# A change to a kernel

A Trainium2 kernel in raw Bass. Each change is traced through the code before it is run; then its result is given, and at the end why.

## The inputs

From the reference program:

~~~python
kernel_name = 'mk_perceiver_d1_seqx_r4_c18f9a'
~~~

The reference program's inputs, by name, type and shape:

~~~text
x: float32 [32, 64, 256]
ctx_1024: float32 [32, 1601, 256]
L0_xattn_W_Q: float32 [256, 256]
L0_xattn_b_Q: float32 [256]
L0_xattn_W_K: float32 [256, 256]
L0_xattn_b_K: float32 [256]
L0_xattn_W_V: float32 [256, 256]
L0_xattn_b_V: float32 [256]
L0_xattn_W_O: float32 [256, 256]
L0_xattn_b_O: float32 [256]
L0_attn_Win: float32 [256, 1024]
L0_attn_bin: float32 [1024]
L0_attn_Wx: float32 [512, 48]
L0_attn_bx: float32 [48]
L0_attn_Wdt: float32 [16, 512]
L0_attn_bdt: float32 [512]
L0_attn_A_log: float32 [512, 16]
L0_attn_Dp: float32 [512]
L0_attn_Wout: float32 [512, 256]
L0_attn_bout: float32 [256]
L0_ffn_router_w: float32 [8, 256]
L0_ffn_router_b: float32 [8]
L0_ffn_w1: float32 [8, 1024, 256]
L0_ffn_b1: float32 [8, 1024]
L0_ffn_w2: float32 [8, 256, 1024]
L0_ffn_b2: float32 [8, 256]
~~~

## The kernel

This version passes the check below. Parts that the changes do not touch are left out, as marked.

~~~python
import concourse.bass as bass
from concourse import mybir
from contextlib import ExitStack
F32 = mybir.dt.float32
F32R = mybir.dt.float32r
ACT = mybir.ActivationFunctionType
ALU = mybir.AluOpType
AX = mybir.AxisListType.X
P = 128
BATCH, LATENTS, DIM = 32, 64, 256
KEYS = 1601
TOK = BATCH * LATENTS
TT = TOK // P
KD = DIM // P
HEADS, HD = 16, 16
HPM = P // HD
GROUPS, HPG = HEADS // 4, 4
# ... lines 18 to 27 left out
BANK = 512
EPS = 1e-5
INNER, STATE, RANK = 512, 16, 16
KI = INNER // P
EXPERTS, FF = 8, 1024
KF = FF // P
TILES = [(s, min(P, KEYS - s)) for s in range(0, KEYS, P)]
CHUNK_TILES = [[0, 1, 2], [3, 4, 5], [6, 7, 8], [9, 10, 11, 12]]
CHUNKS = [(tiles[0] * P, min(KEYS, (tiles[-1] + 1) * P) - tiles[0] * P) for tiles in CHUNK_TILES]
LONGEST = 450
# ... lines 38 to 43 stand in the diff
    return n + n % 2
def column_tiles(v):
    return v.rearrange("(m p) -> p m", p=P)
LN_GROUPS = TOK // BANK
GT = TT // LN_GROUPS
def nothing(engine, g):
# ... lines 50 to 56 stand in the diff
        mean_var = ctx.enter_context(nc.sbuf_tensor(f"{tag}_mean_var", [P, TT, 2], F32))
        rstd = ctx.enter_context(nc.sbuf_tensor(f"{tag}_rstd", [P, TT], F32))
        banks = [ctx.enter_context(nc.psum_tensor(f"{tag}_T{i}", [P, BANK], F32)) for i in range(TURNED)]
        stats_ready = ctx.enter_context(nc.semaphore(f"{tag}_stats_ready"))
        var_ready = ctx.enter_context(nc.semaphore(f"{tag}_var_ready"))
# ... lines 62 to 65 left out
        copied = ctx.enter_context(nc.semaphore(f"{tag}_copied"))
        block = ctx.enter_context(nc.Block())
        if sp_start is not None:
            @block.sync
            def _(sp):
                sp_start(sp)
        if pool_start is not None:
            @block.gpsimd
            def _(pool):
                pool_start(pool)
        @block.vector
        def _(dve):
# ... lines 78 to 86 left out
            def normalize(g):
                part = rstd[:, g * GT:(g + 1) * GT]
# ... lines 89 to 91 left out
                for t in range(g * GT, (g + 1) * GT):
                    nc.vector.tensor_scalar(xn[:, t, :], x_tok[:, t, :], mean_var[:, t, 0:1], rstd[:, t:t + 1],
                                            ALU.subtract, ALU.mult).then_inc(normed, 1)
            for g in range(LN_GROUPS):
# ... lines 96 to 101 stand in the diff
                pe.wait_ge(normed, (g + 1) * GT)
                for k in range(KD):
                    n = g * KD + k
                    if n >= TURNED:
                        pe.wait_ge(copied, n + 1 - TURNED)
# ... lines 107 to 123 left out
        def _(act):
# ... lines 125 to 127 left out
            def copy(g):
                for k in range(KD):
                    n = g * KD + k
                    act.wait_ge(transposed, n + 1)
                    if by_steps:
                        first = g * (BANK // LATENTS)
# ... lines 134 to 136 left out
                    else:
                        nc.scalar.copy(xn_T[:, k, g * BANK:(g + 1) * BANK], banks[n % TURNED][:, :]).then_inc(copied, 1)
            for g in range(LN_GROUPS):
                act_before(act, g)
# ... lines 141 to 184 stand in the diff
            pool.wait_ge(mask_made, 1)
            nc.gpsimd.affine_select(out=tile_mask[:, :], in_=tile_mask[:, :], compare_op=ALU.is_ge,
# ... lines 187 to 190 left out
                                    fill=0.0, base=HD - 1, pattern=[[HD, HPM]], channel_multiplier=-1) \
                .then_inc(mask_made, 1)
# ... lines 193 to 232 stand in the diff
def values_unit(*tiles):
    return [("v", tiles)]
def maxima(c, first, last):
# ... lines 236 to 252 left out
UNITS = [unit for tiles, before, after in PAIRS_OF_TILES for unit in sum(before, []) + after]
# ... lines 254 to 260 left out
for tiles, before, after in PAIRS_OF_TILES:
# ... lines 262 to 270 left out
COPIED_KINDS = ("v",)
CREDIT = 2
STORE_CREDIT = 16
def attention(nc, d, s, batches=BATCH):
    with ExitStack() as ctx:
        def sb(name, shape, dt=F32):
            return ctx.enter_context(nc.sbuf_tensor(name, shape, dt))
        def sem(name):
            return ctx.enter_context(nc.semaphore(name))
# ... lines 280 to 293 left out
        probs = [sb(f"probs{i}", [P, HEADS * LATENTS]) for i in range(2)]
        mixed = [sb(f"mixed{i}", [P, 4 * LATENTS]) for i in range(2)]
# ... lines 296 to 302 stand in the diff
        unit_evacuated = sem("unit_evacuated")
        unit_copied = sem("unit_copied")
# ... lines 305 to 314 left out
        block = ctx.enter_context(nc.Block())
        NC = len(CHUNKS)
        def wait_evacuated(engine, b, u):
            copied = UNITS[u][0] in COPIED_KINDS
            of_engine = [i for i in range(NU) if (UNITS[i][0] in COPIED_KINDS) == copied]
            engine.wait_ge(unit_copied if copied else unit_evacuated, b * len(of_engine) + of_engine.index(u) + 1)
# ... lines 321 to 333 stand in the diff
        def _(pool):
            def mask_queries(b, par, tokens):
                if not isinstance(b, int) or b >= 1:
# ... lines 337 to 345 left out
                shape = [P, KD, HPG, LATENTS]
# ... lines 347 to 366 left out
            for b in range(1, batches):
                prepare(b, b % 2, more=b + 1 < batches)
        @block.vector
# ... lines 370 to 376 stand in the diff
                    .then_inc(hi_split, 1)
            def unit(b, par, u):
# ... lines 379 to 399 left out
                else:
                    shape = [P, 4, P]
# ... lines 402 to 572 left out
def attention_memory(nc, ctx):
    def sb(name, shape, dt=F32):
        return ctx.enter_context(nc.sbuf_tensor(name, shape, dt))
    s = Names()
    s.queries, s.head_mask, s.bk = sb("queries", [P, KD, TOK]), sb("head_mask", [P, HPG]), sb("bk", [P, KD])
    s.one = sb("one", [P, 1])
    s.wk_hi, s.wk_lo = sb("wk_hi", [P, KD, DIM], F32R), sb("wk_lo", [P, KD, DIM], F32R)
# ... lines 580 to 585 stand in the diff
        def sb(name, shape, dt=F32):
            return ctx.enter_context(nc.sbuf_tensor(name, shape, dt))
        def sem(name):
            return ctx.enter_context(nc.semaphore(name))
        G = HEADS // 4
# ... lines 591 to 594 left out
        mixed = sb("mixed_b", [P, BATCH, G, LATENTS])
# ... lines 596 to 598 left out
        wo = sb("wo", [P, G, DIM])
        bv = sb("bv", [P, G])
        bo = sb("bo", [P, DIM])
# ... lines 602 to 608 stand in the diff
        projected, added, bias_added = sem("o_projected"), sem("o_added"), sem("o_bias_added")
        NCH = TOK // BANK
        def sp_start(sp):
            sp.dma_start(inverse[:, :], d.mixed.rearrange("b (j i) n -> b j i n", i=32)[:, :, HD, :]
                         .rearrange("b j n -> (b j) n")).then_inc(sums_loaded, 16)
# ... lines 614 to 620 stand in the diff
            for g in range(G):
                part = mixed_T[:, g, c * BANK:(c + 1) * BANK]
                nc.scalar.activation(part, part, ACT.Identity, bias=bv[:, g:g + 1]).then_inc(biased, 1)
        def act_start(act):
            act.dma_start(bo[:, :], d.b_O.rearrange("(a n) -> a n", a=1).to_broadcast([P, DIM])).then_inc(loaded, 16)
            act.wait_ge(cleared, 2)
            for j in range(4):
                rows = slice(32 * j, 32 * j + HD)
                act.dma_start(wo[rows, :, :], d.W_O.rearrange("(g c e) n -> c e g n", c=4, e=HD)[j]) \
                    .then_inc(loaded, 16)
                act.dma_start(bv[rows, :], d.b_V.rearrange("(g c e) -> c e g", c=4, e=HD)[j],
                              allow_slow_non_contiguous=True).then_inc(loaded, 16)
# ... lines 633 to 639 left out
        def pool_start(pool):
            clear_ssm_weights(nc, pool, s)
            nc.gpsimd.memset(wo[:, :, :], 0.0).then_inc(cleared, 1)
            nc.gpsimd.memset(bv[:, :], 0.0).then_inc(cleared, 1)
            nc.gpsimd.memset(row_of[:, :, :], 0.0).then_inc(row_of_made, 1)
            pool.wait_ge(row_of_made, 1)
            nc.gpsimd.affine_select(out=row_of[:, :, :], in_=row_of[:, :, :], compare_op=ALU.not_equal, fill=1.0,
                                    base=0, pattern=[[-1, P], [0, 32]], channel_multiplier=1) \
                .then_inc(row_of_made, 1)
            pool.wait_ge(loaded, 16 * 9)
            nc.gpsimd.tensor_tensor(s.x_tok[:, :, :], s.x_tok[:, :, :],
                                    bo[:, :].rearrange("p (a n) -> p a n", a=1).to_broadcast([P, TT, DIM]), ALU.add) \
                .then_inc(bias_added, 1)
# ... lines 653 to 671 left out
        def pe_before(pe, c):
            if c == 0:
# ... lines 674 to 676 left out
                pe.wait_ge(loaded, 16 * 9)
            if c + 1 < NCH:
# ... lines 679 to 685 stand in the diff
                    mixed_T[:, :, t * P:(t + 1) * P].rearrange("p g (b l) -> p b g l", l=LATENTS),
                    mixed[:, PAIR * t:PAIR * (t + 1), :, :],
                    spread[t % SPREAD_RING][:, :, :].rearrange("p b (g l) -> p b g l", l=LATENTS), ALU.mult) \
                    .then_inc(divided, 1)
        def dve_before(dve, c):
            if c == 0:
                dve.wait_ge(sums_loaded, 16)
                nc.vector.reciprocal(inverse[:, :], inverse[:, :]).then_inc(inverted, 1)
                divide(dve, 0)
            if c + 1 < NCH:
                divide(dve, c + 1)
            dve.wait_ge(bias_added, 1)
            for t in range(CT * c, CT * (c + 1)):
                dve.wait_ge(projected, t + 1)
                nc.vector.tensor_tensor(s.x_tok[:, t, :], s.x_tok[:, t, :], outs[t % OUTS_RING][:, 0:DIM], ALU.add) \
                    .then_inc(added, 1)
            dve.wait_ge(added, CT * (c + 1))
# ... lines 703 to 708 left out
    def sb(name, shape):
        return ctx.enter_context(nc.sbuf_tensor(name, shape, F32))
# ... lines 711 to 735 left out
def ssm_projections(nc, d, s, xn_T):
    with ExitStack() as ctx:
        def sb(name, shape, dt=F32):
            return ctx.enter_context(nc.sbuf_tensor(name, shape, dt))
        def sem(name):
            return ctx.enter_context(nc.semaphore(name))
        BANKS, RING, ZRING = 8, 6, 4
# ... lines 743 to 748 left out
        banks = [ctx.enter_context(nc.psum_tensor(f"s_bank{i}", [P, BANK], F32)) for i in range(BANKS)]
# ... lines 750 to 756 left out
        block = ctx.enter_context(nc.Block())
# ... lines 758 to 778 left out
        def _(pool):
            for n in range(TT):
                pool.wait_ge(rounded, n + 1)
                nc.gpsimd.tensor_tensor(lost[n % RING][:, :], s.steps[:, n, 0, :], lost[n % RING][:, :],
                                        ALU.subtract).then_inc(lost_ready, 1)
# ... lines 784 to 899 left out
STEPS = LATENTS
TILE_STEPS = P // BATCH
NQ = P // BATCH
NG = STATE // NQ
def of_steps(d):
    return d.results[0:4 * TOK, :].rearrange("(r a) n -> r (a n)", a=4)
def ssm_scan(nc, d, s):
    with ExitStack() as ctx:
        def sb(name, shape, dt=F32):
# ... lines 909 to 922 stand in the diff
        z = [sb(f"zg{i}", [P, KI, P]) for i in range(2)]
        a_rep = s.a_rep
# ... lines 925 to 939 stand in the diff
        block = ctx.enter_context(nc.Block())
        @block.sync
        def _(sp):
# ... lines 943 to 947 left out
            for t in range(STEPS):
                if t >= LOADS:
                    sp.wait_ge(added, 2 * (t - LOADS) + 2)
                rows = of_steps(d)[t * BATCH:(t + 1) * BATCH, :]
                for q in range(NQ):
                    sp.dma_start(steps_in[t % LOADS][BATCH * q:BATCH * (q + 1), :, :].rearrange("p i n -> p (i n)"),
                                 rows).then_inc(steps_loaded[t % LOADS], 16)
                if t == 0:
# ... lines 956 to 965 stand in the diff
                    sp.dma_start(s.bout[:, :], d.bout.rearrange("(a n) -> a n", a=1).to_broadcast([P, DIM])) \
# ... lines 967 to 984 left out
        def _(pool):
            pool.wait_ge(a_made, NG)
            for t in range(1, STEPS):
                pool.wait_ge(steps_loaded[t % LOADS], 16 * NQ * (t // LOADS + 1))
                for i in range(2):
# ... lines 990 to 998 stand in the diff
            for g in range(NG):
# ... lines 1000 to 1006 stand in the diff
                act.wait_ge(added, 2 * t + i + 1)
                if t >= HS:
                    act.wait_ge(steps_summed, (t - HS) // TILE_STEPS + 1)
                nc.scalar.copy(h[t % HS][:, 2 * i:2 * i + 2, :], state[i][:, :, :]).then_inc(h_copied, 1)
# ... lines 1011 to 1020 left out
        def _(dve):
            for g in range(NG):
# ... lines 1023 to 1048 stand in the diff
                dve.wait_ge(h_copied, 2 * (t - 1) + i + 1)
                nc.vector.tensor_tensor(state[i][:, :, :], decay[u % DS][:, :, :], state[i][:, :, :], ALU.mult) \
                    .then_inc(kept_done, 1)
            def copy_steps(n):
                dve.wait_ge(steps_summed, n + 1)
                if n >= 2:
                    dve.wait_ge(y_summed, n - 1)
                nc.vector.tensor_copy(part[n % 2][:, :], y_steps[n % 2][:, :]).then_inc(steps_copied, 1)
# ... lines 1057 to 1083 stand in the diff
            gate(TT - 2)
            gate(TT - 1)
        @block.tensor
        def _(pe):
# ... lines 1088 to 1093 left out
            def add(t, i):
                if t == 0:
                    pe.wait_ge(a_made, NG)
                else:
# ... lines 1098 to 1107 stand in the diff
            def sum_states(n, g):
                if g == 0:
                    pe.wait_ge(c_diag_done, TILE_STEPS * (n + 1))
# ... lines 1111 to 1113 left out
                for i in range(TILE_STEPS):
                    t = n * TILE_STEPS + i
                    last = nc.tensor.matmul(y_steps[n % 2][BATCH * i:BATCH * (i + 1), :], c_diag[t % CS][:, g, :],
                                            h[t % HS][:, g, :], start=(g == 0), stop=(g == NG - 1),
                                            skip_group_check=True)
# ... lines 1119 to 1131 stand in the diff
            pe.wait_ge(skip_made, KI)
            for t in range(STEPS):
                add(t, 0)
                add(t, 1)
                n, step = divmod(t, TILE_STEPS)
# ... lines 1137 to 1150 left out
def ssm_output(nc, d, s, xn, xn_T, logits_bank):
    with ExitStack() as ctx:
        RING = 3
        banks = [ctx.enter_context(nc.psum_tensor(f"out_bank{i}", [P, BANK], F32)) for i in range(RING)]
        rw = ctx.enter_context(nc.sbuf_tensor("rw", [P, KD, EXPERTS], F32))
        rw_loaded = ctx.enter_context(nc.semaphore("rw_loaded"))
        projected = ctx.enter_context(nc.semaphore("out_projected"))
        added = ctx.enter_context(nc.semaphore("out_added"))
        bias_added = ctx.enter_context(nc.semaphore("out_bias_added"))
        def sp_start(sp):
            sp.dma_start(rw[:, :, :], d.router_w_T.rearrange("(k p) e -> p k e", p=P)).then_inc(rw_loaded, 16)
        def pool_start(pool):
            for t in range(TT):
                nc.gpsimd.tensor_tensor(s.x_tok[:, t, :], s.x_tok[:, t, :], s.bout[:, :], ALU.add) \
                    .then_inc(bias_added, 1)
# ... lines 1166 to 1173 left out
        def pe_after(pe, g):
            pe.wait_ge(rw_loaded, 16)
            for t in range(g * GT, (g + 1) * GT):
                for k in range(KD):
                    nc.tensor.matmul(logits_bank[:, t * EXPERTS:(t + 1) * EXPERTS], xn_T[:, k, t * P:(t + 1) * P],
                                     rw[:, k, :], start=(k == 0), stop=(k == KD - 1))
        def dve_before(dve, g):
            for t in range(g * GT, (g + 1) * GT):
                dve.wait_ge(bias_added, t + 1)
                dve.wait_ge(projected, t + 1)
                nc.vector.tensor_tensor(s.x_tok[:, t, :], s.x_tok[:, t, :], banks[t % RING][:, 0:DIM], ALU.add) \
                    .then_inc(added, 1)
            dve.wait_ge(added, (g + 1) * GT)
# ... lines 1187 to 1190 left out
ST = SLOTS // P
# ... lines 1192 to 1196 left out
        def sb(name, shape, dt=F32):
            return ctx.enter_context(nc.sbuf_tensor(name, shape, dt))
        def sem(name):
            return ctx.enter_context(nc.semaphore(name))
# ... lines 1201 to 1211 left out
        before = sb("before", [P, TT, E, E])
# ... lines 1213 to 1242 left out
        loaded = sem("r_loaded")
# ... lines 1244 to 1247 left out
        step = sem("r_step")
# ... lines 1249 to 1252 left out
        block = ctx.enter_context(nc.Block())
        @block.sync
        def _(sp):
            sp.dma_start(rb[:, :], d.router_b.rearrange("(a e) -> a e", a=1).to_broadcast([P, E])).then_inc(loaded, 16)
            for i in range(2):
                sp.dma_start(d.rows[0:2 * TOK, :].rearrange("(t i p) n -> p t i n", p=P, i=2)[:, :, i, :], xn[:, :, :]) \
                    .then_inc(rows_stored, 16)
            sp.wait_ge(zeros_made, 1)
            sp.dma_start(d.rows[2 * TOK:2 * TOK + P, :], zeros[:, :]).then_inc(rows_stored, 16)
            sp.dma_start(s.b1_all[:, :, :], d.b1_T.rearrange("e p k -> p e k")).then_inc(s.biases_loaded, 16)
            sp.dma_start(s.b2_all[:, :, :], d.b2.rearrange("(a e) n -> a e n", a=1).to_broadcast([P, EXPERTS, DIM])) \
                .then_inc(s.biases_loaded, 16)
            sp.wait_ge(blocks_known, 1)
            load_weights(sp, d, s, 0, 0)
            sp.wait_ge(rows_stored, 48)
# ... lines 1268 to 1307 left out
        def _(act):
            act.wait_ge(shifted, 1)
            nc.scalar.activation(coef[:, :, :], coef[:, :, :], ACT.Exp).then_inc(exped, 1)
# ... lines 1311 to 1407 left out
        def sb(name, shape, dt=F32):
            return ctx.enter_context(nc.sbuf_tensor(name, shape, dt))
        def sem(name):
            return ctx.enter_context(nc.semaphore(name))
# ... lines 1412 to 1419 left out
        rows = [sb(f"rows{i}", [P, ST, DIM]) for i in range(2)]
# ... lines 1421 to 1439 left out
        down_done, y_done = sem("down_done"), sem("y_done2")
        block = ctx.enter_context(nc.Block())
# ... lines 1442 to 1445 left out
        def _(sp):
            def load(j, par, more):
                if isinstance(j, int) and j == 0:
                    return
                at_least(sp, w1_split, j - 1)
                at_least(sp, w2_split, j - 1)
                load_weights(sp, d, s, j, par)
            each_block(sp, load)
# ... lines 1454 to 1596 left out
            turn(0, 0)
            each_block(pe, compute)
# ... lines 1599 to 1607 stand in the diff
        def _(sp):
# ... lines 1609 to 1626 stand in the diff
                    for t in range(GT):
                        x = s.x_tok[:, g * GT + t, :]
                        nc.vector.scalar_tensor_tensor(x, fetched[g][:, t, i, :],
                                                       s.weight[:, i, g * GT + t:g * GT + t + 1], x,
                                                       ALU.mult, ALU.add).then_inc(added, 1)
def perceiver(nc, d):
    with ExitStack() as ctx:
# ... lines 1634 to 1651 stand in the diff
        s.block_expert = sb("block_expert", [P, BLOCKS], U32)
        with ExitStack() as inner:
            s.a, s.dp = inner.enter_context(nc.sbuf_tensor("a", [P, KI, STATE], F32)), \
                inner.enter_context(nc.sbuf_tensor("dp", [P, KI], F32))
            ssm_weights(nc, inner, s)
            xn_T = inner.enter_context(nc.sbuf_tensor("xn_T", [P, KD, TOK], F32))
            attention_output(nc, d, s, xn, xn_T)
            s.xs = inner.enter_context(nc.sbuf_tensor("xs", [P, KI, TOK], F32))
# ... lines 1660 to 1696 left out
def build(nc, shapes):
    def array(name):
        return nc.dram_tensor(f"in_{name}", shapes[name], F32, kind="ExternalInput").ap()
    d = Names()
    d.x, d.ctx_T = array("x"), array("ctx_T")
    d.W_Q, d.b_Q, d.W_K, d.b_K = array("W_Q"), array("b_Q"), array("W_K"), array("b_K")
    d.W_V, d.b_V, d.W_O, d.b_O = array("W_V"), array("b_V"), array("W_O"), array("b_O")
# ... lines 1704 to 1708 left out
    d.mixed = nc.dram_tensor("scratch_mixed", (BATCH, P, DIM), F32).ap()
    d.z = nc.dram_tensor("scratch_z", (KI, P, TOK), F32).ap()
    d.bc = nc.dram_tensor("scratch_bc", (2, STATE, TOK), F32).ap()
    d.rows = nc.dram_tensor("scratch_rows", (2 * TOK + P, DIM), F32).ap()
# ... lines 1713 to 1723 left out
~~~

## The check

Each version is built for the chip and then run in the instruction-level simulator with its race detector on. The run must end, and the outputs must be finite and agree with the reference within bounds. A version can fail by a data race, a semaphore race, a deadlock, NaN or inf, wrong values, a read of memory that it has not written, or a refusal by the build. The simulator fills memory that was never written with NaN and refuses most reads of bytes that still belong to an earlier tile.

## Change 1, to the kernel above

~~~diff
--- before.py
+++ after.py
@@ -38,6 +38,7 @@
 NT = len(TILES)
 KEYS_EVEN = KEYS + KEYS % 2
 VW = HD + 1
+TOKENS_LOADED, MIXED_LOADED, RESULTS_LOADED = 16, 32, 48
 class Names:
     pass
 def even(n):
@@ -50,7 +51,7 @@
     pass
 def normalize_and_transpose(nc, tag, x_tok, xn, xn_T, ident, sp_start=None, pool_start=None,
                             pe_before=nothing, act_before=nothing, dve_before=nothing, pe_after=nothing,
-                            by_steps=False):
+                            act_after=nothing, dve_end=None, by_steps=False):
     with ExitStack() as ctx:
         TURNED = 3
         stats = ctx.enter_context(nc.sbuf_tensor(f"{tag}_stats", [P, TT, 6], F32))
@@ -96,6 +97,8 @@
                 dve_before(dve, g)
                 statistics(g)
                 normalize(g)
+            if dve_end is not None:
+                dve_end(dve)
         @block.tensor
         def _(pe):
             def turn(g):
@@ -141,44 +144,52 @@
                 root(g)
                 if g >= 1:
                     copy(g - 1)
+                if g >= 2:
+                    act_after(act, g - 2)
             copy(LN_GROUPS - 1)
+            act_after(act, LN_GROUPS - 2)
+            act_after(act, LN_GROUPS - 1)
 def load_constants(nc, d, s):
     with ExitStack() as ctx:
-        loaded = ctx.enter_context(nc.semaphore("constants_loaded"))
         filled = ctx.enter_context(nc.semaphore("constants_filled"))
         block = ctx.enter_context(nc.Block())
         @block.sync
         def _(sp):
-            sp.dma_start(s.x_tok[:, :, :], d.x.rearrange("(t p) d -> p t d", p=P)).then_inc(loaded, 16)
-            sp.wait_ge(loaded, 16)
+            def load_x(g):
+                tiles = slice(g * GT, (g + 1) * GT)
+                sp.dma_start(s.x_tok[:, tiles, :], d.x.rearrange("(t p) d -> p t d", p=P)[:, tiles, :]) \
+                    .then_inc(s.group_loaded[g], 16)
+            load_x(0)
+            load_x(1)
+            sp.dma_start(s.wq[:, :, :], d.W_Q.rearrange("(k p) n -> p k n", p=P)).then_inc(s.q_loaded, 16)
+            sp.dma_start(s.bq[:, :], column_tiles(d.b_Q), allow_slow_non_contiguous=True).then_inc(s.q_loaded, 16)
+            load_x(2)
+            load_x(3)
+            for dst, src in ((s.wk, d.W_K), (s.wv, d.W_V)):
+                sp.dma_start(dst[:, :, :], src.rearrange("(k p) n -> p k n", p=P)).then_inc(s.kv_loaded, 16)
+            sp.dma_start(s.bk[:, :], column_tiles(d.b_K), allow_slow_non_contiguous=True).then_inc(s.kv_loaded, 16)
+            for c in range(2):
+                load_context(sp, d, s, 0, c)
         @block.gpsimd
         def _(pool):
             nc.gpsimd.memset(s.ident[:, :], 0.0).then_inc(filled, 1)
             pool.wait_ge(filled, 1)
             nc.gpsimd.affine_select(out=s.ident[:, :], in_=s.ident[:, :], compare_op=ALU.not_equal, fill=1.0,
                                     base=0, pattern=[[-1, P]], channel_multiplier=1).then_inc(filled, 1)
-def project_queries(nc, d, s, xn_T):
+def load_context(sp, d, s, b, c):
+    start, size = CHUNKS[c]
+    sp.dma_start(s.ctx_whole[c % 2][:, :, 0:size],
+                 d.ctx_T[bass.ds(b, 1), :, start:start + size]
+                 .rearrange("a (k p) s -> p (a k) s", p=P)).then_inc(s.ctx_loaded[c % 2], 16)
+def normalize_and_project_queries(nc, d, s, xn, xn_T):
     with ExitStack() as ctx:
-        wq = ctx.enter_context(nc.sbuf_tensor("wq", [P, KD, DIM], F32))
-        wk = ctx.enter_context(nc.sbuf_tensor("wk", [P, KD, DIM], F32))
-        wv = ctx.enter_context(nc.sbuf_tensor("wv", [P, KD, DIM], F32))
-        bq = ctx.enter_context(nc.sbuf_tensor("bq", [P, KD], F32))
         tile_mask = ctx.enter_context(nc.sbuf_tensor("tile_mask", [P, HPM], F32))
         banks = [ctx.enter_context(nc.psum_tensor(f"q_bank{i}", [P, BANK], F32)) for i in range(4)]
-        loaded = ctx.enter_context(nc.semaphore("q_loaded"))
         mask_made = ctx.enter_context(nc.semaphore("mask_made"))
         hi_made = ctx.enter_context(nc.semaphore("weights_hi_made"))
         projected = ctx.enter_context(nc.semaphore("q_projected"))
         copied = ctx.enter_context(nc.semaphore("q_copied"))
-        block = ctx.enter_context(nc.Block())
-        @block.sync
-        def _(sp):
-            for dst, src in ((wq, d.W_Q), (wk, d.W_K), (wv, d.W_V)):
-                sp.dma_start(dst[:, :, :], src.rearrange("(k p) n -> p k n", p=P)).then_inc(loaded, 16)
-            sp.dma_start(bq[:, :], column_tiles(d.b_Q), allow_slow_non_contiguous=True).then_inc(loaded, 16)
-            sp.dma_start(s.bk[:, :], column_tiles(d.b_K), allow_slow_non_contiguous=True).then_inc(loaded, 16)
-        @block.gpsimd
-        def _(pool):
+        def pool_start(pool):
             nc.gpsimd.memset(s.one[:, :], 1.0)
             nc.gpsimd.memset(s.ctx_whole[(len(CHUNKS) - 1) % 2][:, :, CHUNKS[-1][1]:LONGEST], 0.0)
             nc.gpsimd.memset(tile_mask[:, :], 1.0).then_inc(mask_made, 1)
@@ -193,40 +204,40 @@
             pool.wait_ge(mask_made, 3)
             nc.gpsimd.tensor_tensor(s.head_mask[:, :], tile_mask[:, 0:HPG], tile_mask[:, HPG:HPM], ALU.add) \
                 .then_inc(mask_made, 1)
-        @block.vector
-        def _(dve):
-            dve.wait_ge(loaded, 80)
-            nc.vector.tensor_copy(s.wk_hi[:, :, :], wk[:, :, :]).then_inc(hi_made, 1)
-            nc.vector.tensor_copy(s.wv_hi[:, :, :], wv[:, :, :]).then_inc(hi_made, 1)
+        def dve_before(dve, g):
+            dve.wait_ge(s.group_loaded[g], TOKENS_LOADED)
+        def dve_end(dve):
+            dve.wait_ge(s.kv_loaded, 48)
+            nc.vector.tensor_copy(s.wk_hi[:, :, :], s.wk[:, :, :]).then_inc(hi_made, 1)
+            nc.vector.tensor_copy(s.wv_hi[:, :, :], s.wv[:, :, :]).then_inc(hi_made, 1)
             dve.wait_ge(hi_made, 2)
-            for lo, whole, hi in ((s.wk_lo, wk, s.wk_hi), (s.wv_lo, wv, s.wv_hi)):
+            for lo, whole, hi in ((s.wk_lo, s.wk, s.wk_hi), (s.wv_lo, s.wv, s.wv_hi)):
                 nc.vector.tensor_tensor(lo[:, :, :], whole[:, :, :], hi[:, :, :].bitcast(F32), ALU.subtract) \
                     .then_inc(hi_made, 1)
             for v in s.values:
                 nc.vector.memset(v[:, :, :, HD:VW], 1.0)
-        @block.tensor
-        def _(pe):
-            pe.wait_ge(loaded, 80)
-            n = 0
+        def pe_after(pe, c):
+            if c == 0:
+                pe.wait_ge(s.q_loaded, 32)
             for m in range(KD):
-                for c in range(TOK // BANK):
-                    if n >= 4:
-                        pe.wait_ge(copied, n - 3)
-                    for k in range(KD):
-                        last = nc.tensor.matmul(banks[n % 4][:, :], wq[:, k, m * P:(m + 1) * P],
-                                                xn_T[:, k, c * BANK:(c + 1) * BANK],
-                                                start=(k == 0), stop=(k == KD - 1))
-                    last.then_inc(projected, 1)
-                    n += 1
-        @block.scalar
-        def _(act):
-            n = 0
+                n = c * KD + m
+                if n >= 4:
+                    pe.wait_ge(copied, n - 3)
+                for k in range(KD):
+                    last = nc.tensor.matmul(banks[n % 4][:, :], s.wq[:, k, m * P:(m + 1) * P],
+                                            xn_T[:, k, c * BANK:(c + 1) * BANK],
+                                            start=(k == 0), stop=(k == KD - 1))
+                last.then_inc(projected, 1)
+        def act_after(act, c):
+            if c == 0:
+                act.wait_ge(s.q_loaded, 32)
             for m in range(KD):
-                for c in range(TOK // BANK):
-                    act.wait_ge(projected, n + 1)
-                    nc.scalar.activation(s.queries[:, m, c * BANK:(c + 1) * BANK], banks[n % 4][:, :],
-                                         ACT.Identity, bias=bq[:, m:m + 1]).then_inc(copied, 1)
-                    n += 1
+                n = c * KD + m
+                act.wait_ge(projected, n + 1)
+                nc.scalar.activation(s.queries[:, m, c * BANK:(c + 1) * BANK], banks[n % 4][:, :],
+                                     ACT.Identity, bias=s.bq[:, m:m + 1]).then_inc(copied, 1)
+        normalize_and_transpose(nc, "ln1", s.x_tok, xn, xn_T, s.ident, pool_start=pool_start, dve_before=dve_before,
+                                dve_end=dve_end, pe_after=pe_after, act_after=act_after)
 PAIRS = [0, 2, 1, 3, 4, 6, 5, 7]
 def keys_unit(m, c):
     return [("k", m, c)]
@@ -296,7 +307,6 @@
         work = [ctx.enter_context(nc.psum_tensor(f"work{i}", [P, BANK], F32)) for i in range(WORK_BANKS)]
         scores = [ctx.enter_context(nc.psum_tensor(f"scores{i}", [P, KD * BANK], F32)) for i in range(2)]
         acc = ctx.enter_context(nc.psum_tensor("acc", [P, BANK], F32))
-        ctx_loaded = [sem(f"ctx_loaded{i}") for i in range(2)]
         hi_split = sem("hi_split")
         lo_split = sem("lo_split")
         unit_done = sem("unit_done")
@@ -321,13 +331,11 @@
         @block.sync
         def _(sp):
             def load(b):
-                for c, (start, size) in enumerate(CHUNKS):
+                for c in range(NC):
                     g = b * NC + c
-                    if not isinstance(b, int) or g >= 2:
+                    if g >= 2:
                         sp.wait_ge(lo_split, g - 1)
-                    sp.dma_start(s.ctx_whole[c % 2][:, :, 0:size],
-                                 d.ctx_T[bass.ds(b, 1), :, start:start + size]
-                                 .rearrange("a (k p) s -> p (a k) s", p=P)).then_inc(ctx_loaded[c % 2], 16)
+                        load_context(sp, d, s, b, c)
             for b in range(batches):
                 load(b)
         @block.gpsimd
@@ -370,7 +378,7 @@
         def _(dve):
             def split(b, c):
                 n = even(CHUNKS[c][1])
-                dve.wait_ge(ctx_loaded[c % 2], (b * (NC // 2) + c // 2 + 1) * 16)
+                dve.wait_ge(s.ctx_loaded[c % 2], (b * (NC // 2) + c // 2 + 1) * 16)
                 if not isinstance(b, int) or b >= 1:
                     dve.wait_ge(unit_done, (b - 1) * NU + LAST_OF_CHUNK[c] + 1)
                 nc.vector.tensor_copy(ctx_hi[c][:, :, 0:n], s.ctx_whole[c % 2][:, :, 0:n]) \
@@ -580,6 +588,7 @@
     s.wv_hi, s.wv_lo = sb("wv_hi", [P, KD, DIM], F32R), sb("wv_lo", [P, KD, DIM], F32R)
     s.ctx_whole = [sb(f"ctx_whole{i}", [P, KD, LONGEST]) for i in range(2)]
     s.values = [sb(f"values{i}", [P, NT, HEADS, VW]) for i in range(2)]
+    s.ctx_loaded = [ctx.enter_context(nc.semaphore(f"ctx_loaded{i}")) for i in range(2)]
     return s
 def attention_output(nc, d, s, xn, xn_T):
     with ExitStack() as ctx:
@@ -602,7 +611,6 @@
         spread = [ctx.enter_context(nc.psum_tensor(f"o_spread{i}", [P, PAIR, G * LATENTS], F32)) for i in range(SPREAD_RING)]
         outs = [ctx.enter_context(nc.psum_tensor(f"o_outs{i}", [P, BANK], F32)) for i in range(OUTS_RING)]
         loaded, cleared, sums_loaded = sem("o_loaded"), sem("o_cleared"), sem("o_sums_loaded")
-        mixed_loaded = [sem(f"mixed_loaded{c}") for c in range(TOK // BANK)]
         row_of_made = sem("row_of_made")
         inverted, spread_done, divided, biased = (
             sem("o_inverted"), sem("o_spread_done"), sem("o_divided"), sem("o_biased"))
@@ -614,7 +622,7 @@
             for c in range(NCH):
                 batches = slice(c * CB, (c + 1) * CB)
                 sp.dma_start(mixed[:, batches, :, :].rearrange("p b g l -> p b (g l)"),
-                             d.mixed.rearrange("b p n -> p b n")[:, batches, :]).then_inc(mixed_loaded[c], 16)
+                             d.mixed.rearrange("b p n -> p b n")[:, batches, :]).then_inc(s.group_loaded[c], 16)
             load_ssm_weights(sp, d, s)
         def add_values_bias(act, c):
             act.wait_ge(divided, CT * (c + 1))
@@ -679,7 +687,7 @@
                 spread_inverses(pe, c + 1)
             project(pe, c)
         def divide(dve, c):
-            dve.wait_ge(mixed_loaded[c], 16)
+            dve.wait_ge(s.group_loaded[c], MIXED_LOADED)
             for t in range(CT * c, CT * (c + 1)):
                 dve.wait_ge(spread_done, t + 1)
                 nc.vector.tensor_tensor(
@@ -909,14 +917,15 @@
             return ctx.enter_context(nc.sbuf_tensor(name, shape, dt))
         def sem(name):
             return ctx.enter_context(nc.semaphore(name))
+        DVE_FEATURES = 192
+        POOL_FEATURES = INNER - DVE_FEATURES
         LOADS, DS, CS, BS, HS = 6, 4, 12, 3, 8
-        b_of = [sb(f"b_of{i}", [P, NQ, STEPS]) for i in range(2)]
+        b_of = sb("b_of", [P, 2, NQ, STEPS])
         c_of = sb("c_of", [P, NG, STEPS])
-        same_batch = sb("same_batch", [P, BATCH])
         skip = sb("skip", [P, KI, P])
         a_wide = sb("a_wide", [P, NG, INNER])
         steps_in = [sb(f"steps_in{i}", [P, 2, INNER]) for i in range(LOADS)]
-        b_diag = [[sb(f"b_diag{n}_{i}", [P, NQ, BATCH]) for i in range(2)] for n in range(BS)]
+        b_diag = [sb(f"b_diag{i}", [P, 2, NQ, BATCH]) for i in range(BS)]
         c_diag = [sb(f"c_diag{i}", [P, NG, BATCH]) for i in range(CS)]
         decay = [sb(f"decay{i}", [P, 2, INNER]) for i in range(DS)]
         part = [sb(f"y_tokens{i}", [P, INNER]) for i in range(2)]
@@ -925,15 +934,18 @@
         h = s.h + [sb(f"h{i}", [P, NG, INNER])[:, :, :] for i in range(HS - len(s.h))]
         state = [ctx.enter_context(nc.psum_tensor(f"state{i}", [P, 2, INNER], F32)) for i in range(2)]
         y_steps = [ctx.enter_context(nc.psum_tensor(f"y_steps{i}", [P, INNER], F32)) for i in range(2)]
-        y = [ctx.enter_context(nc.psum_tensor(f"y{i}", [P, KI, P], F32)) for i in range(2)]
+        y = ctx.enter_context(nc.psum_tensor("y", [P, KI, P], F32))
+        fixed = ctx.enter_context(nc.psum_tensor("fixed", [P, BANK], F32))
+        same_batch = fixed[:, 2 * DVE_FEATURES:2 * DVE_FEATURES + BATCH]
+        a_rest = fixed[:, 0:2 * DVE_FEATURES].rearrange("p (g n) -> p g n", g=2)
         b_cleared, bc_loaded, wout_loaded = sem("b_cleared"), sem("bc_loaded"), sem("wout_loaded")
         x_stored, x_turned = sem("x_stored"), sem("x_turned")
         steps_loaded = [sem(f"steps_loaded{i}") for i in range(LOADS)]
         z_loaded = [sem(f"z_loaded{i}") for i in range(2)]
         batches_matched, skip_made = sem("batches_matched"), sem("skip_made")
-        a_widened, a_turned, a_made = sem("a_widened"), sem("a_turned"), sem("a_made")
+        a_widened, a_turned, a_made, a_parted = sem("a_widened"), sem("a_turned"), sem("a_made"), sem("a_parted")
         b_diag_done, c_diag_done = sem("b_diag_done"), sem("c_diag_done")
-        arg_done, decay_done = sem("arg_done"), sem("decay_done")
+        pool_arg_done, dve_arg_done, decay_done = sem("pool_arg_done"), sem("dve_arg_done"), sem("decay_done")
         kept_done, added, h_copied = sem("kept_done"), sem("added"), sem("h_copied")
         steps_summed, steps_copied, y_summed, y_done = (
             sem("steps_summed"), sem("steps_copied"), sem("y_summed"), sem("y_done"))
@@ -956,10 +968,10 @@
                     for q in range(NQ):
                         sp.dma_start(c_of[BATCH * q:BATCH * (q + 1), :, :],
                                      d.bc[1].rearrange("(g q) (b t) -> q b g t", q=NQ, b=BATCH)[q]).then_inc(bc_loaded, 16)
-                    sp.wait_ge(b_cleared, 2)
+                    sp.wait_ge(b_cleared, 1)
                     for g in range(NG):
                         first = 2 * BATCH * (g % 2)
-                        sp.dma_start(b_of[g // 2][first:first + BATCH, :, :],
+                        sp.dma_start(b_of[first:first + BATCH, g // 2, :, :],
                                      d.bc[0].rearrange("(g q) (b t) -> g b q t", q=NQ, b=BATCH)[g]).then_inc(bc_loaded, 16)
                 if t == 5:
                     sp.dma_start(s.wout[:, :, :], d.Wout.rearrange("(k p) n -> p k n", p=P)).then_inc(wout_loaded, 16)
@@ -990,9 +1002,10 @@
                     u = 2 * (t - 1) + i
                     if u >= DS:
                         pool.wait_ge(kept_done, u - DS + 1)
-                    nc.gpsimd.tensor_tensor(decay[u % DS][:, :, :],
-                                            steps_in[t % LOADS][:, 0:1, :].to_broadcast([P, 2, INNER]),
-                                            a_rep[:, 2 * i:2 * i + 2, :], ALU.mult).then_inc(arg_done, 1)
+                    n = POOL_FEATURES if i == 1 else INNER
+                    nc.gpsimd.tensor_tensor(decay[u % DS][:, :, 0:n],
+                                            steps_in[t % LOADS][:, 0:1, 0:n].to_broadcast([P, 2, n]),
+                                            a_rep[:, 2 * i:2 * i + 2, 0:n], ALU.mult).then_inc(pool_arg_done, 1)
         @block.scalar
         def _(act):
             act.wait_ge(a_turned, NG)
@@ -1000,7 +1013,9 @@
                 nc.scalar.activation(a_rep[:, g, :], state[g // 2][:, g % 2, :], ACT.Exp).then_inc(a_made, 1)
             def decays(t, i):
                 u = 2 * (t - 1) + i
-                act.wait_ge(arg_done, u + 1)
+                act.wait_ge(pool_arg_done, u + 1)
+                if i == 1:
+                    act.wait_ge(dve_arg_done, t)
                 nc.scalar.activation(decay[u % DS][:, :, :], decay[u % DS][:, :, :], ACT.Exp, scale=-1.0) \
                     .then_inc(decay_done, 1)
             def copy(t, i):
@@ -1023,26 +1038,35 @@
                 nc.vector.tensor_copy(a_wide[:, g, :].rearrange("p (k q b) -> p k q b", k=KI, q=NQ),
                                       s.a[:, :, NQ * g:NQ * (g + 1)].rearrange("p k (q a) -> p k q a", a=1)
                                       .to_broadcast([P, KI, NQ, BATCH])).then_inc(a_widened, 1)
-            nc.vector.tensor_reduce(same_batch[:, :], s.ident[:, :].rearrange("p (q b) -> p b q", q=NQ), AX, ALU.add) \
+            nc.vector.tensor_reduce(same_batch, s.ident[:, :].rearrange("p (q b) -> p b q", q=NQ), AX, ALU.add) \
                 .then_inc(batches_matched, 1)
-            for i in range(2):
-                nc.vector.memset(b_of[i][:, :, :], 0.0).then_inc(b_cleared, 1)
+            nc.vector.memset(b_of[:, :, :, :], 0.0).then_inc(b_cleared, 1)
             for k in range(KI):
                 nc.vector.tensor_scalar(skip[:, k, :], s.ident[:, :], s.dp[:, k:k + 1], None, ALU.mult) \
                     .then_inc(skip_made, 1)
-            def diagonals(ring, of, t, done):
-                shape = [P, NG, BATCH]
-                nc.vector.tensor_tensor(ring[:, :, :], of[:, :, t:t + 1].to_broadcast(shape),
-                                        same_batch[:, :].rearrange("p (a b) -> p a b", a=1).to_broadcast(shape),
-                                        ALU.mult).then_inc(done, 1)
-            def b_diagonals(t, i):
+            def b_diagonals(t):
                 if t >= BS:
-                    dve.wait_ge(added, 2 * (t - BS) + i + 1)
-                diagonals(b_diag[t % BS][i], b_of[i], t, b_diag_done)
+                    dve.wait_ge(added, 2 * (t - BS) + 2)
+                shape = [P, 2 * NQ, BATCH]
+                nc.vector.tensor_tensor(b_diag[t % BS][:, :, :, :].rearrange("p i q b -> p (i q) b"),
+                                        b_of[:, :, :, t:t + 1].rearrange("p i q a -> p (i q) a").to_broadcast(shape),
+                                        same_batch.rearrange("p (a b) -> p a b", a=1).to_broadcast(shape),
+                                        ALU.mult).then_inc(b_diag_done, 1)
             def c_diagonals(t):
                 if t >= CS:
                     dve.wait_ge(steps_summed, (t - CS) // TILE_STEPS + 1)
-                diagonals(c_diag[t % CS], c_of, t, c_diag_done)
+                shape = [P, NG, BATCH]
+                nc.vector.tensor_tensor(c_diag[t % CS][:, :, :], c_of[:, :, t:t + 1].to_broadcast(shape),
+                                        same_batch.rearrange("p (a b) -> p a b", a=1).to_broadcast(shape),
+                                        ALU.mult).then_inc(c_diag_done, 1)
+            def rest_of_argument(t):
+                u = 2 * (t - 1) + 1
+                dve.wait_ge(steps_loaded[t % LOADS], 16 * NQ * (t // LOADS + 1))
+                if u >= DS:
+                    dve.wait_ge(kept_done, u - DS + 1)
+                nc.vector.tensor_tensor(decay[u % DS][:, :, POOL_FEATURES:INNER],
+                                        steps_in[t % LOADS][:, 0:1, POOL_FEATURES:INNER].to_broadcast([P, 2, DVE_FEATURES]),
+                                        a_rest, ALU.mult).then_inc(dve_arg_done, 1)
             def keep(t, i):
                 u = 2 * (t - 1) + i
                 dve.wait_ge(decay_done, u + 1)
@@ -1057,27 +1081,30 @@
             def gate(n):
                 dve.wait_ge(y_summed, n + 1)
                 dve.wait_ge(z_loaded[n % 2], 16 * (n // 2 + 1))
-                nc.vector.tensor_tensor(s.y[:, :, n * P:(n + 1) * P], y[n % 2][:, :, :], z[n % 2][:, :, :], ALU.mult) \
+                nc.vector.tensor_tensor(s.y[:, :, n * P:(n + 1) * P], y[:, :, :], z[n % 2][:, :, :], ALU.mult) \
                     .then_inc(y_done, 1)
             dve.wait_ge(batches_matched, 1)
             dve.wait_ge(bc_loaded, 16 * 2 * NQ)
-            for t in range(2):
-                for i in range(2):
-                    b_diagonals(t, i)
+            dve.wait_ge(a_made, NG)
+            nc.vector.tensor_copy(a_rest, a_rep[:, 2:4, POOL_FEATURES:INNER]).then_inc(a_parted, 1)
+            dve.wait_ge(a_parted, 1)
+            b_diagonals(0)
+            b_diagonals(1)
             c_diagonals(0)
+            rest_of_argument(1)
             for t in range(1, STEPS):
+                n, step = divmod(t, TILE_STEPS)
                 keep(t, 0)
                 if t + 1 < STEPS:
-                    b_diagonals(t + 1, 0)
+                    b_diagonals(t + 1)
                 c_diagonals(t)
+                if n >= 3 and step == 1:
+                    gate(n - 3)
                 keep(t, 1)
                 if t + 1 < STEPS:
-                    b_diagonals(t + 1, 1)
-                n, step = divmod(t, TILE_STEPS)
+                    rest_of_argument(t + 1)
                 if n >= 2 and step == 0:
                     copy_steps(n - 2)
-                if n >= 3 and step == 1:
-                    gate(n - 3)
             gate(TT - 3)
             copy_steps(TT - 2)
             copy_steps(TT - 1)
@@ -1098,10 +1125,11 @@
                     pe.wait_ge(kept_done, 2 * (t - 1) + i + 1)
                 if i == 0:
                     pe.wait_ge(steps_loaded[t % LOADS], 16 * NQ * (t // LOADS + 1))
-                pe.wait_ge(b_diag_done, 2 * t + i + 1)
+                if i == 0:
+                    pe.wait_ge(b_diag_done, t + 1)
                 for j in range(2):
                     rows = slice(2 * BATCH * j, 2 * BATCH * (j + 1))
-                    last = nc.tensor.matmul(state[i][:, j, :], b_diag[t % BS][i][rows, :, :].rearrange("p q b -> p (q b)"),
+                    last = nc.tensor.matmul(state[i][:, j, :], b_diag[t % BS][rows, i, :, :].rearrange("p q b -> p (q b)"),
                                             steps_in[t % LOADS][rows, 1, :], start=(t == 0), stop=True,
                                             skip_group_check=True)
                 last.then_inc(added, 1)
@@ -1119,13 +1147,13 @@
                 if g == NG - 1:
                     last.then_inc(steps_summed, 1)
             def turn(n, k):
-                if k == 0 and n >= 2:
-                    pe.wait_ge(y_done, n - 1)
-                nc.tensor.matmul(y[n % 2][:, k, :], skip[:, k, :], s.xs[:, k, n * P:(n + 1) * P],
+                if k == 0 and n >= 1:
+                    pe.wait_ge(y_done, n)
+                nc.tensor.matmul(y[:, k, :], skip[:, k, :], s.xs[:, k, n * P:(n + 1) * P],
                                  start=(k == 0), stop=False, skip_group_check=True)
                 if k == 0:
                     pe.wait_ge(steps_copied, n + 1)
-                last = nc.tensor.matmul(y[n % 2][:, k, :], part[n % 2][:, k * P:(k + 1) * P], s.ident[:, :],
+                last = nc.tensor.matmul(y[:, k, :], part[n % 2][:, k * P:(k + 1) * P], s.ident[:, :],
                                         start=False, stop=True, skip_group_check=True)
                 if k == KI - 1:
                     last.then_inc(y_summed, 1)
@@ -1599,9 +1627,7 @@
 def combine(nc, d, s):
     with ExitStack() as ctx:
         fetched = [ctx.enter_context(nc.sbuf_tensor(f"fetched{g}", [P, GT, 2, DIM], F32)) for g in range(LN_GROUPS)]
-        fetched_sem = [ctx.enter_context(nc.semaphore(f"fetched_sem{g}")) for g in range(LN_GROUPS)]
         added = ctx.enter_context(nc.semaphore("c_added"))
-        stored = ctx.enter_context(nc.semaphore("stored"))
         block = ctx.enter_context(nc.Block())
         results = d.results[0:2 * TOK, :].rearrange("(t p) n -> p t n", p=P)
         @block.sync
@@ -1609,18 +1635,18 @@
             for g in range(LN_GROUPS):
                 sp.dma_start(fetched[g][:, :, :, :].rearrange("p t i n -> p (t i) n"),
                              results[:, 2 * g * GT:2 * (g + 1) * GT, :]) \
-                    .then_inc(fetched_sem[g], 16)
+                    .then_inc(s.group_loaded[g], 16)
             for g in range(LN_GROUPS):
                 sp.wait_ge(added, 2 * GT * (g + 1))
                 for i in range(TILE_STEPS):
                     sp.dma_start(d.out.rearrange("(b t i) n -> i b t n", b=BATCH, i=TILE_STEPS)[i]
                                  [:, g * GT:(g + 1) * GT, :],
-                                 s.x_tok[BATCH * i:BATCH * (i + 1), g * GT:(g + 1) * GT, :]).then_inc(stored, 16)
-            sp.wait_ge(stored, 16 * TILE_STEPS * LN_GROUPS)
+                                 s.x_tok[BATCH * i:BATCH * (i + 1), g * GT:(g + 1) * GT, :]).then_inc(s.stored, 16)
+            sp.wait_ge(s.stored, 16 * TILE_STEPS * LN_GROUPS)
         @block.vector
         def _(dve):
             for g in range(LN_GROUPS):
-                dve.wait_ge(fetched_sem[g], 16)
+                dve.wait_ge(s.group_loaded[g], RESULTS_LOADED)
                 for i in range(2):
                     if i > 0:
                         dve.wait_ge(added, 2 * GT * g + GT)
@@ -1634,18 +1660,24 @@
         def sb(name, shape, dt=F32):
             return ctx.enter_context(nc.sbuf_tensor(name, shape, dt))
         x_tok, ident = sb("x_tok", [P, TT, DIM]), sb("ident", [P, P])
+        stored = ctx.enter_context(nc.semaphore("stored"))
+        group_loaded = [ctx.enter_context(nc.semaphore(f"group_loaded{g}")) for g in range(LN_GROUPS)]
         with ExitStack() as inner:
             s = attention_memory(nc, inner)
-            s.x_tok, s.ident = x_tok, ident
-            load_constants(nc, d, s)
+            s.x_tok, s.ident, s.group_loaded = x_tok, ident, group_loaded
             with ExitStack() as first:
                 xn_T = first.enter_context(nc.sbuf_tensor("xn_T1", [P, KD, TOK], F32))
                 xn = first.enter_context(nc.sbuf_tensor("xn1", [P, TT, DIM], F32))
-                normalize_and_transpose(nc, "ln1", x_tok, xn, xn_T, ident)
-                project_queries(nc, d, s, xn_T)
+                s.wq, s.wk, s.wv = [first.enter_context(nc.sbuf_tensor(name, [P, KD, DIM], F32))
+                                    for name in ("wq", "wk", "wv")]
+                s.bq = first.enter_context(nc.sbuf_tensor("bq", [P, KD], F32))
+                s.q_loaded = first.enter_context(nc.semaphore("q_loaded"))
+                s.kv_loaded = first.enter_context(nc.semaphore("kv_loaded"))
+                load_constants(nc, d, s)
+                normalize_and_project_queries(nc, d, s, xn, xn_T)
             attention(nc, d, s)
         s = Names()
-        s.x_tok, s.ident = x_tok, ident
+        s.x_tok, s.ident, s.stored, s.group_loaded = x_tok, ident, stored, group_loaded
         xn = sb("xn", [P, TT, DIM])
         s.weight = sb("weight", [P, 2, TT])
         s.row_in, s.row_out = sb("row_in", [P, SLOT_TILES], U32), sb("row_out", [P, SLOT_TILES], U32)
~~~

### Trace

1. Hunks in order.
- Constants 16/32/48 name levels of `group_loaded[g]`.
- `normalize_and_transpose` gains `act_after` and `dve_end`.
- `load_constants` issues all first loads (x in 4 groups, weights, biases, context chunks 0 and 1) and waits for none.
- `project_queries` is folded into the ln1 block: `q_bank0..3`, `q_loaded`, `kv_loaded`, PE/ACT order by group.
- Attention: `load` issues only g >= 2; `ctx_loaded` moves to `s`.
- Output: `mixed_loaded` becomes `group_loaded`.
- Scan: one `b_of`, merged `b_diag`, `same_batch` and `a_rest` in PSUM bank `fixed`, one `y` bank, the decay argument split between Pool and DVE, `gate` moved earlier.
- Combine: `stored` and `group_loaded` come from the outer scope.

2. First loads: who waits? `load_x(g)` adds 16 to `group_loaded[g]`; `dve_before` waits 16 for each g of 0..3 before `statistics(g)`. `q_loaded` gets two DMAs, total 32, awaited by PE (for `wq`) and ACT (for `bq`) at c = 0. `kv_loaded` gets wk, wv and bk, total 48, awaited in `dve_end`. Every wait asks for the whole sum, so the Trainium skill's DMA warning about partial counts on a shared semaphore does not bite. All these loads are therefore done before `first` frees its memory.

3. Does the Pool memset of `ctx_whole[1]` meet the DMA in flight there? CHUNKS sizes are 384, 384, 384, 449, and LONGEST is 450. The memset covers column 449 only; `load_context(.., 0, 1)` writes columns 0:384. Disjoint. Chunk 3 writes 0:449 later, and column 449 keeps its zero.

4. Attention loads. For b = 0, g = 2 and 3 wait `lo_split` 1 and 2, then load; for b = 1, g = 4 waits 3. `split(0,0)` wants 16 and `split(0,2)` wants 32 on `ctx_loaded[0]`: one earlier DMA plus one here. For b = 1, c = 0: (2+0+1)*16 = 48. The counts match, and each second load follows the split that consumed the first.

5. Can the ln1 block deadlock? ACT order: root 0; root 1, copy 0; root 2, copy 1, act_after 0; root 3, copy 2, act_after 1; copy 3, act_after 2, act_after 3. PE `turn(3)` at n = 7 needs ln1 copied 5, which is copy(2) k = 0, ahead of act_after 1. `pe_after(2)` at n = 4 needs q copied 1 from act_after 0; `pe_after(3)` needs 3 and 4 from act_after 1. act_after(0) needs `pe_after(0)`, whose place in the PE loop lies in left-out lines. With pe_after interleaved by group, either after turn(g) or one group behind, there is no cycle. Were all pe_after calls after all turns, act_after(0) would block root(3). That place is not printed, and its wait on xn_T copies is not either.

6. PSUM there: three `ln1_T` banks and four `q_bank` banks make 7. Each q bank passes from PE to ACT through `projected`, and back through `copied` n-3. No sharing.

7. `group_loaded` later: the mixed load raises it 16 to 32, and `divide(c)` waits 32; results raise it to 48, and combine waits 48. Each level was awaited before the next DMA is issued in a later block, so only one increment can meet each wait. The second `Names()` gets `stored` and `group_loaded`. Fine.

8. Scan PSUM: `state` 2 x 2 banks, `y_steps` 2, `y` 1, `fixed` 1, total 8, as before. `fixed` holds columns 0:384 and 384:416 of 512. Legality: DVE writes fp32 to it; `tensor_reduce`, `tensor_copy`, `b_diagonals`, `c_diagonals` and `rest_of_argument` each have at most one PSUM tensor input. Only DVE touches that bank, so there is no collision.

9. Are its reads ordered? `batches_matched` 1 precedes the diagonals, and `a_parted` 1 precedes `rest_of_argument`. `dve.wait_ge(a_made, NG)` follows a_widened and skip on the DVE queue, so PE and ACT can finish `a_rep` without DVE.

10. `b_of` [P,2,4,64]: (i q) merges at stride 64 because 4*64 = 256. A single memset gives `b_cleared` 1, as SP now waits; g = 0..3 land at partitions 0 or 64 of halves 0,0,1,1. Unloaded partitions are zero. `bc_loaded` is 8*16 = 128, as awaited.

11. `b_diagonals(t)`, one increment: add(t,0) waits t+1, and add(t,1) comes later on PE. Reuse at t = 3 waits `added` 2, both adds of step 0; at t = 63, 122, both adds of 60. Right.

12. Split argument. Pool writes 0:512 for i = 0 and 0:320 for i = 1; DVE writes 320:512 for i = 1 with `a_rest` from `a_rep[:, 2:4, 320:512]`. ACT at u = 2t-1 waits `pool_arg_done` 2t and `dve_arg_done` t. Slot reuse: t = 3, u = 5 waits `kept_done` 2, so u = 1 is consumed. In DVE order, rest(t+1) needs 2t-2, the keeps through t-1, which are already issued. Could SP reload `steps_in` under the DVE read? The reload waits for added(t), which follows kept(t,1), decay_done and dve_arg_done t. Ordered.

13. Single `y`: `turn(m,0)` waits `y_done` m, which is gate(m-1). gate(m-1) sits at DVE t = 4m+9, after keep(t,0) and before keep(t,1). turn(m,0) also needs copy_steps(m), at DVE t = 4m+8. If PE issues turn(m,0) after the adds of 4m+8, does gate(m-1) need anything later from PE? keep(4m+9,0) needs h_copied of (4m+8,0), so add(4m+8,0), already done; that copy's `steps_summed` m+1 is needed by copy_steps(m) anyway. b_diagonals(4m+10) needs the adds of 4m+7; c_diagonals(4m+9) needs `steps_summed` m. No cycle. PE's placement of turn is left out; a slot one step earlier would hang, but four k over four steps fits 4m+8+k.

14. First and last: gate(0) at t = 13 frees turn(1). In the loop gate(12) is at t = 61; the tail is gate 13, copies 14 and 15, gates 14 and 15. turn(14) needs gate(13) and copy 14, both ahead; turn(15) needs gate(14), which needs only turn(14). Ends cleanly.

15. Accumulation in `y`: k = 0 starts and clears the bank's bits; later k overwrite on clear bits, then add. The Trainium skill's PSUM rule allows that, and y_done keeps DVE reads off the bank during PE writes.

16. Weighing: no printed line yields a certain fault. The riskiest access is the next tile's write into the single `y` bank, closed by `pe.wait_ge(y_done, n)`. What remains is a hang through unseen PE placement. The forecast is a pass.

Verdict before the run: it passes the check (chance of passing: 85 in 100).

### Result

The version passed the check. It also gave the right result on a Trainium2 chip.

## Why change 1 passed

A near version failed with a data race:

~~~text
RaceCondition: Single-core race (core 0)
WRITE(xn) without proper synchronization with prior op READ(xn) which is DVE instruction #1718, but this WRITE is only synchronized with DVE instructions through #1711.
Prior Instruction I-29805 : DVE TensorCopy wait:S[bc_loaded]>=128 out=[dt.float32@fixed_set:[[512, 128], [1, 384]]] in=[dt.float32@xn_set+1344:[[4096, 128], [512, 2], [1, 192]]]  update:S[a_parted]++1
Current Instruction I-29105 : ACT Activation out=[dt.float32@xn_set+1024:[[4096, 128], [1, 512]]] in=[dt.float32@state1_set:[[1024, 128], [1, 512]], 0, 1, 0] func=ActivationFunctionType.Exp  update:S[a_made]++1
~~~

From that version to this one (the hunks that bear on the fault; 12 others are left out):

~~~diff
--- before.py
+++ after.py
@@ -1086,4 +1086,5 @@
             dve.wait_ge(batches_matched, 1)
             dve.wait_ge(bc_loaded, 16 * 2 * NQ)
+            dve.wait_ge(a_made, NG)
             nc.vector.tensor_copy(a_rest, a_rep[:, 2:4, POOL_FEATURES:INNER]).then_inc(a_parted, 1)
             dve.wait_ge(a_parted, 1)
~~~

The easiest place to break is the new read of `a_rep` on DVE. ACT writes those bytes once, in `nc.scalar.activation(a_rep[:, g, :], ...).then_inc(a_made, 1)`. The change makes DVE copy columns 320 to 511 of rows 2 and 3 into `a_rest`.

`dve.wait_ge(a_made, NG)` keeps this right: NG is 4, one increment per activation, so the copy starts after all four writes. The wait cannot stall, since the `a_wide` copies stand earlier on DVE.

The near version lacks that line. Its copy waits only `S[bc_loaded]>=128` and reads `xn_set+1344`, which is 2*512+320, in two runs of 192 at step 512. The named ACT write covers `xn_set+1024` for 512 elements, the g = 2 row; `a_rep` lies in the memory of `xn`. Columns 320 to 511 overlap with nothing ordering the pair. The message shows the copy as the prior operation, so it read before the exponentials were written.

The deciding rule is in the Trainium skill's architecture page: engines run in parallel and synchronize only through semaphores. The 12 other hunks between the two versions are left out above as not bearing on the fault. The passing version also gave the right result on a Trainium2 chip; no chip run of the near version is shown.

The trace in hindsight. The forecast was right. Step 9 came nearest: it cites `dve.wait_ge(a_made, NG)`, but only to show that PE and ACT can finish; it never says that the wait orders the copy after ACT's writes to `a_rep`. Step 16 ranks the `y` bank as riskiest instead.

Step 14 is false in "which needs only turn(14)": `gate(14)` also waits `z_loaded[0]` at 128 and stands behind `copy_steps(15)` on DVE. Its conclusion stands.

Step 5 on the place of `pe_after`, and step 13's "four k over four steps fits 4m+8+k", rested on left-out lines. The pass settles that neither placement in the kernel hangs; there `turn(m, k)` follows the adds of 4m+9+k, not 4m+8+k.

To carry over. When a change lets a second engine read a buffer that another engine computes once at setup, check that the reader is ordered behind the last of that producer's writes, as here by waiting for the full count of its semaphore; an unrelated load wait in front of the read does not order it.
